# A change to a kernel

A Trainium2 kernel in raw Bass. Each change is traced through the code before it is run; then its result is given, and at the end why.

## The inputs

From the reference program:

~~~python
kernel_name = 'mk_conv_seq_d1_conv_nchw32_0fd8ea'
_drawn_inputs = setup_inputs
def setup_inputs(seed: int = 0):
    np.random.seed(seed)
    _w = jnp.asarray
    def _rec_inputs():
        import jax
        import jax.numpy as jnp
        _gk = jax.random.key(seed)
        x = -7.109e-05 + 0.9999 * jax.random.normal(jax.random.fold_in(_gk, 1), (8, 32, 512, 512), jnp.float32)
        return x
    x = _rec_inputs()
    def _L0_conv_setup():
        import jax, jax.numpy as jnp
        import numpy as np
        from jax import lax
        B, CIN, COUT, H, W, K, KS = (8, 32, 32, 512, 512, 4, 3)
        EPS = 1e-05
        key = jax.random.key(seed)
        ks = jax.random.split(key, 4)
        x = jax.random.normal(ks[0], (B, CIN, H, W), jnp.float32)
        kernels = jax.random.normal(ks[1], (K, COUT, CIN, KS, KS), jnp.float32) * 0.05
        w_att = jax.random.normal(ks[2], (K, CIN), jnp.float32) * 0.1
        b_att = jax.random.normal(ks[3], (K,), jnp.float32) * 0.01
        gamma = jnp.ones((COUT,), jnp.float32)
        beta = jnp.zeros((COUT,), jnp.float32)
        return {'x': x, 'kernels': kernels, 'w_att': w_att, 'b_att': b_att, 'gamma': gamma, 'beta': beta}
    _L0_conv_all = _L0_conv_setup()
    _L0_conv_in = {k: v for k, v in _L0_conv_all.items() if k in ('kernels', 'w_att', 'b_att', 'gamma', 'beta', )}
    del _L0_conv_all
    return {
        "x": x,
        "L0_conv_kernels": _L0_conv_in["kernels"],
        "L0_conv_w_att": _L0_conv_in["w_att"],
        "L0_conv_b_att": _L0_conv_in["b_att"],
        "L0_conv_gamma": _L0_conv_in["gamma"],
        "L0_conv_beta": _L0_conv_in["beta"],
    }
def setup_inputs(seed=0):
    import zlib
    import numpy as np
    out = dict(_drawn_inputs(seed))
    spreads = {'L0_conv_gamma': (1.0, 0.2), 'L0_conv_beta': (0.0, 0.1)}
    factors = {'L0_conv_w_att': 56.985, 'L0_conv_b_att': 4.224}
    for name, (base, spread) in spreads.items():
        noise = np.random.default_rng([zlib.crc32(name.encode()), seed]).standard_normal(out[name].shape)
        drawn = base * np.exp(spread * noise) if base else spread * noise
        out[name] = jnp.asarray(drawn.astype(out[name].dtype))
    for name, factor in factors.items():
        out[name] = (out[name] * factor).astype(out[name].dtype)
    return out
~~~

## The kernel

This version passes the check below. Parts that the changes do not touch are left out, as marked.

~~~python
from contextlib import ExitStack
import concourse.bass as bass
from concourse import mybir
ALU = mybir.AluOpType
ACT = mybir.ActivationFunctionType
AX_X = mybir.AxisListType.X
F32 = mybir.dt.float32
F32R = mybir.dt.float32r
P = 128
EPS = 1e-5
def dynamic_conv_batchnorm_relu(
    nc: bass.Bass,
# ... lines 13 to 19 left out
):
    B, CI, H, W = x.shape
    K, CO, _, KS, _ = kernels.shape
    assert (CI, CO, KS) == (32, 32, 3) and K * CO == P
    TAPS = KS + 1
# ... lines 25 to 35 stand in the diff
    RING_OUT = 3
    RING_IN = 4
    QUAD = 4
    UNITS = CO // QUAD
    ALL_UNITS = B * UNITS
    STRETCH = WIN * X
    UNIT = QUAD * FLAT
    HALVES = 2
    WARM = 16
    assert TILES % 2 == 0 and CI == TILES
    with ExitStack() as ctx:
        def sb(name, shape, dt=F32):
            return ctx.enter_context(nc.sbuf_tensor(name, shape, dt))
        def sem(name):
            return ctx.enter_context(nc.semaphore(name))
        PITCH = TILES * WIN * X + 1024
# ... lines 52 to 88 stand in the diff
        att = sb("att", [P, K])
        stats = sb("stats", [P, CHUNKS, 6])
        triples = sb("triples", [P, B + 1, 3])
        count = sb("count", [P, 1])
# ... lines 93 to 107 left out
        ps = ctx.enter_context(nc.psum_tensor("ps", [P, 8, BANK], F32))
# ... lines 109 to 111 left out
        x_loaded = [sem(f"x_loaded{i}") for i in range(2)]
# ... lines 113 to 115 left out
        half_loaded = {key: sem(f"half_loaded{key[0]}_{key[1]}") for key in early_half}
        out_written = [sem(f"out_written{i}") for i in range(RING_OUT)]
        tail_written = sem("tail_written")
        pool_summed = sem("pool_summed")
        last_summed = sem("last_summed")
        last_half_loaded = sem("last_half_loaded")
        zeros_set = sem("zeros_set")
# ... lines 123 to 128 stand in the diff
        taps_turned = sem("taps_turned")
        w_each_done = sem("w_each_done")
# ... lines 131 to 134 left out
        w_sum_chain = sem("w_sum_chain")
        w_head_ready = sem("w_head_ready")
# ... lines 137 to 147 stand in the diff
        aggr_done = sem("aggr_done")
        fin_chain = sem("fin_chain")
# ... lines 150 to 153 left out
        varsum_ready = sem("varsum_ready")
# ... lines 155 to 160 stand in the diff
            step(b, 0, 0)
            step(b, 1, 1)
            with eng.Fori(1, TILES // 2 - 1) as j:
                step(b, 2 * j, 0)
# ... lines 165 to 174 left out
        def fixed(v):
            return isinstance(v, int)
# ... lines 177 to 189 left out
        def writes_until(slot, n, half=0):
# ... lines 191 to 193 left out
        def _(sp):
            def load_channel(b, c, slot, signal):
                src = x[bass.ds(b, 1), bass.ds(c, 1), :, :].rearrange("b c (p h) w -> (b c p) (h w)", p=P)
                sp.dma_start(arena[:, slot, :], src).then_inc(signal, 16)
# ... lines 198 to 222 stand in the diff
                    load_channel(0, 4 * u + s, s, first_loaded[s])
            def raw_of(n, pieces):
                b, u = n // UNITS, n % UNITS
                i = b // (B // 2)
                src = raws[i][b - i * B // 2, QUAD * G * u:QUAD * G * (u + 1), 0:TILES * STRETCH]
                return src.rearrange("(c q) (t h x) -> c h t q x", c=QUAD, t=TILES, h=pieces)
            def read(n, only=None):
                slot = (n - 1) % RING_IN
                src = raw_of(n, 1)
                for c in range(QUAD) if only is None else [only]:
                    dst = read_tile[slot][c:P:QUAD, :].rearrange("p (q x) -> p q x", q=G)
                    sp.dma_start(dst, src[c, 0, :, :, :]).then_inc(read_loaded[slot], 16)
            def read_whole(n):
                slot = (n - 1) % RING_IN
                src = raw_of(n, 1)[:, 0, :, :, :].rearrange("c t q x -> t c q x")
                sp.dma_start(read_tile[slot].rearrange("p (q x) -> p q x", q=G), src).then_inc(read_loaded[slot], 16)
# ... lines 239 to 254 stand in the diff
                for c, s in channels:
                    sp.wait_ge(pool_summed, CI * (b + 1) + c - 1)
                    load_channel(b + 1, c, 2 + s, pool_loaded[s])
            def sample(b, i):
                if fixed(b) and b == B - 1:
# ... lines 260 to 270 left out
            def last_sample(b):
                early = [(0, 0, c) for c in range(QUAD)] + [(n, None, c) for n in (1, 2) for c in range(QUAD)]
                for t in range(TILES):
                    tile(b, t, t % 2, [])
# ... lines 275 to 280 stand in the diff
                        n, half, c = early[t - 2]
                        if half is None:
                            read(n, c)
# ... lines 284 to 290 stand in the diff
            read_half(4, 0)
            sp.wait_ge(pair_done, PAIRS * B * TILES)
            read_half(3, 1)
            read_half(4, 1)
            for i in range(2):
                sp.wait_ge(raw_written[i], 16 * B * TILES // 2)
            for n in range(1 + RING_IN, ALL_UNITS - 1):
                sp.wait_ge(normalised, steps_until(n - RING_IN + 1))
                read_whole(n)
            n = ALL_UNITS - 1
            sp.wait_ge(normalised, steps_until(n - RING_IN + 1))
            src = raw_of(n, HALVES)
            for half in range(HALVES):
                signal = last_half_loaded if half else read_loaded[(n - 1) % RING_IN]
                for c in range(QUAD):
                    dst = read_tile[(n - 1) % RING_IN][c:P:QUAD, :].rearrange("p (q h x) -> p h q x", q=G, h=HALVES)
                    sp.dma_start(dst[:, half, :, :], src[c, half, :, :, :]).then_inc(signal, 16)
            for slot in range(RING_OUT):
                sp.wait_ge(out_written[slot], 16 * writes_until(slot, ALL_UNITS - 2))
            sp.wait_ge(tail_written, 16 * TAIL_WRITES)
# ... lines 311 to 318 stand in the diff
            pool.wait_ge(consts_set, 2)
            nc.gpsimd.affine_select(out=ident[:, :], in_=ident[:, :], compare_op=ALU.not_equal, fill=1.0,
                                    base=0, pattern=[[-1, P]], channel_multiplier=1).then_inc(consts_set, 1)
            for off in range(G):
                pool.wait_ge(same_channel_set, 1 + off)
                nc.gpsimd.affine_select(out=same_channel[:, :, :], in_=same_channel[:, :, :],
# ... lines 325 to 338 stand in the diff
                nc.scalar.activation(arena[:, slot, :], arena[:, slot, :], ACT.Copy,
                                     accum_out=sums[:, bass.ds(c, 1)]).then_inc(pool_summed, 1)
            def sum_next(b, c, s):
                act.wait_ge(pool_loaded[s], 8 * (CI * (b - 1) + c - s) + 16)
                sum_channel(c, 2 + s)
            def exponentials(b):
# ... lines 345 to 366 stand in the diff
                nc.scalar.activation(raw_tile[:, slot, 4 * half:4 * half + 4, :].rearrange("p w c -> p (w c)"),
                                     ps[:, bank:bank + 2, :].rearrange("p a n -> p (a n)"),
                                     ACT.Copy).then_inc(raw_copied, 1)
            def write_raw(b, t, slot, i):
                act.wait_ge(raw_copied, PAIRS * (TILES * b + t) + PAIRS)
                dst = raws[i][bass.ds(b - i * B // 2, 1), :, bass.ds(WIN * X * t, WIN * X)]
                dst = dst.rearrange("b p x -> (b p) x")
                act.dma_start(dst, raw_tile[:, slot, :, :].rearrange("p w x -> p (w x)")).then_inc(raw_written[slot], 16)
            params = [(watt[:, :, :], w_att), (batt[:, :], b_att), (gam[:, :], gamma), (bet[:, :], beta)]
            for c in range(CI):
# ... lines 377 to 379 left out
                if c == 0:
                    act.dma_start(k_raw[:, :, :, :], kernels.rearrange("k o i u v -> (k o) i u v")).then_inc(kernels_loaded, 16)
                if 4 <= c < 4 + len(params):
                    to, of = params[c - 4]
                    act.dma_start(to, of.partition_broadcast(P)).then_inc(params_loaded, 16)
# ... lines 385 to 412 stand in the diff
                    copy_pair(n, 1, slot)
                    write_raw(b, t, slot, i)
            def pool_next(b, t, slot):
                if fixed(b) and b == B - 1:
                    return
                if fixed(t) and t == 0:
# ... lines 419 to 426 stand in the diff
            act.wait_ge(scale_ready, 2)
# ... lines 428 to 434 stand in the diff
                b, u = n // UNITS, n % UNITS
                return out[b, QUAD * u:QUAD * (u + 1), :, :].rearrange("c (t h k r) x -> h k t c (r x)", t=TILES, h=HALVES, k=parts)
            done = 0
            for n in range(ALL_UNITS):
                u = n % UNITS
                slot = (n - 1) % RING_IN
# ... lines 441 to 447 stand in the diff
                            act.wait_ge(read_loaded[slot], 16 * sum(reads_of(m) for m in range(1, n + 1) if (m - 1) % RING_IN == slot))
                        elif n == ALL_UNITS - 1:
                            act.wait_ge(last_half_loaded, 16 * QUAD)
                        if n == ALL_UNITS - 1:
                            act.wait_ge(normalised, steps_until(n))
# ... lines 453 to 459 stand in the diff
                    else:
                        out_slot = (HALVES * n + half) % RING_OUT
                        to = out_half[out_slot]
                        if HALVES * n + half >= RING_OUT:
                            act.wait_ge(out_written[out_slot], 16 * writes_until(out_slot, n, half))
# ... lines 465 to 467 left out
                    dst = rows_of(n, parts)
                    rows = WIN // 2 // parts
                    for k in range(parts):
# ... lines 471 to 478 left out
                        act.dma_start(dst[half, k, :, :, :], to[:, UNIT // 2 // parts * k:UNIT // 2 // parts * (k + 1)]).then_inc(
# ... lines 480 to 510 stand in the diff
                dve.wait_ge(pool_total, b + 1)
                nc.vector.tensor_scalar(pooled[:, :], ps[:, 3, 0:CI], 1.0 / (H * W), None,
                                        ALU.mult).then_inc(pool_total_read, 1)
                dve.wait_ge(pool_total_read, b + 1)
                nc.vector.tensor_tensor(prod[:, :, :], watt[:, :, :],
                                        pooled[:, :].unsqueeze(1).to_broadcast([P, K, CI]),
                                        ALU.mult).then_inc(att_chain, 1)
                dve.wait_ge(att_chain, k0 + 1)
                nc.vector.tensor_reduce(logit[:, :], prod[:, :, :], AX_X, ALU.add).then_inc(att_chain, 1)
                dve.wait_ge(att_chain, k0 + 2)
                nc.vector.tensor_tensor(logit[:, :], logit[:, :], batt[:, :], ALU.add).then_inc(att_chain, 1)
                dve.wait_ge(att_chain, k0 + 3)
                nc.vector.tensor_reduce(small[:, 2:3], logit[:, :], AX_X, ALU.max).then_inc(att_chain, 1)
                dve.wait_ge(att_chain, k0 + 4)
                nc.vector.tensor_scalar(small[:, 0:1], small[:, 2:3], -1.0, None, ALU.mult).then_inc(logits_ready, 1)
            def combine(b):
                k0 = W_SUM_STEPS * b
                dve.wait_ge(exp_ready, b + 1)
                nc.vector.reciprocal(small[:, 3:4], small[:, 1:2]).then_inc(w_sum_chain, 1)
                dve.wait_ge(w_sum_chain, k0 + 1)
                nc.vector.tensor_scalar(att[:, :], expo[:, :], small[:, 3:4], None, ALU.mult).then_inc(w_sum_chain, 1)
                if fixed(b) and b == 0:
                    dve.wait_ge(w_each_done, 1)
                for k in range(K):
                    one = w_each[:, k, :, :, :, :].rearrange("p s o r f -> p (s o r f)")
                    dve.wait_ge(w_sum_chain, k0 + 2 + k)
                    if k == 0:
                        last = nc.vector.tensor_scalar(w_sum[:, :], one, att[:, 0:1], None, ALU.mult)
                    else:
                        last = nc.vector.scalar_tensor_tensor(out=w_sum[:, :], in0=one, scalar=att[:, k:k + 1],
                                                              in1=w_sum[:, :], op0=ALU.mult, op1=ALU.add)
                    last.then_inc(w_sum_chain, 1)
            def split_w_rest(b):
                dve.wait_ge(w_head_ready, b + 1)
                if not fixed(b) or b > 0:
                    dve.wait_ge(pair_done, PAIRS * TILES * b)
# ... lines 547 to 566 stand in the diff
                    last = nc.vector.bn_stats(stats[:, bass.ds(4 * t + 2 * half + a, 1), :].rearrange("p o s -> p (o s)"),
                                              raw_tile[:, slot, 4 * half + 2 * a:4 * half + 2 * a + 2, :]
                                              .rearrange("p w c -> p (w c)"))
                last.then_inc(stats_done, 1)
# ... lines 571 to 587 left out
            for of, to in ((gam, unit_gamma), (bet, unit_beta)):
                for c in range(QUAD):
                    if c == 0:
                        last = nc.vector.tensor_scalar(to[:, :], of[:, 0:CO:QUAD], quarter_of[:, 0:1], None, ALU.mult)
                    else:
                        dve.wait_ge(affine_set, steps)
                        last = nc.vector.scalar_tensor_tensor(out=to[:, :], in0=of[:, c:CO:QUAD], scalar=quarter_of[:, c:c + 1],
                                                              in1=to[:, :], op0=ALU.mult, op1=ALU.add)
                    last.then_inc(affine_set, 1)
                    steps += 1
            dve.wait_ge(same_channel_set, 1 + G)
            nc.vector.tensor_reduce(unit_of[:, :], same_channel[:, :, 0].rearrange("p (u c) -> p u c", c=QUAD), AX_X,
                                    ALU.add).then_inc(affine_set, 1)
            nc.vector.tensor_reduce(row_quarter[:, :], same_channel[:, :, 0].rearrange("p (u c) -> p c u", c=QUAD), AX_X,
                                    ALU.add).then_inc(affine_set, 1)
# ... lines 603 to 639 stand in the diff
            pair_stats(B * TILES - 1, TILES - 1, 1, 1)
            aggregate(B, CHUNKS - 2, CHUNKS, PAIRS * TILES * B)
# ... lines 642 to 648 left out
            dve.wait_ge(affine_set, 2 * QUAD + 3)
# ... lines 650 to 667 left out
            link(nc.vector.tensor_tensor(square, unit_scale[:, :], mean, ALU.mult))
# ... lines 669 to 682 stand in the diff
                first = fixed(b) and b == 0
                last = nc.tensor.matmul(ps[:, 3, 0:CI], ones[:, :], sums[:, :], start=True, stop=not first)
                if first:
                    pe.wait_ge(last_summed, 1)
                    last = nc.tensor.matmul(ps[:, 3, CI - 1:CI], ones[:, :], last_sum[:, :], start=False, stop=True)
                last.then_inc(pool_total, 1)
# ... lines 689 to 750 stand in the diff
            pe.wait_ge(same_channel_set, 1 + G)
            pe.wait_ge(mean_ready, 1)
            pe.wait_ge(raw_copied, PAIRS * B * TILES)
            sel = same_channel[:, :, :].rearrange("p c g -> p (c g)")
            nc.tensor.matmul(ps[:, 0, 0:1], sel, total[:, 0:1], start=True, stop=True).then_inc(meansum_ready, 1)
# ... lines 756 to 775 left out
~~~

## The check

Each version is built for the chip and then run in the instruction-level simulator with its race detector on. The run must end, and the outputs must be finite and agree with the reference within bounds. A version can fail by a data race, a semaphore race, a deadlock, NaN or inf, wrong values, a read of memory that it has not written, or a refusal by the build. The simulator fills memory that was never written with NaN and refuses most reads of bytes that still belong to an earlier tile. The race detector takes semaphore waits and drains, with what follows from them, as order. Queue order serves between TensorE's matmuls and transposes, except in the row-tile case below; on another engine it does not order a compute instruction's write after an earlier compute instruction's read, whatever the distance. It also counts as data races, when nothing orders them, two engines on one PSUM bank and 32-partition quadrant, reads included; two matmuls from different row tiles of one tiling mode into one bank and quadrant; and two Pool instructions in which different Q7 cores both read or both write the same 16 partitions, the cores being counted from each operand's start partition. A wait on an engine's compute instruction covers its earlier compute instructions. Most reads of SBUF or PSUM bytes last written under another tensor's name are refused, padding included.

## Change 1, to the kernel above

~~~diff
--- before.py
+++ after.py
@@ -25,11 +25,10 @@
     X = W // 2
     WIN = 8
     TILES = H // (2 * WIN)
-    LOADED = WIN // 2 + 1
     PAIRS = 2
     G = P // CI
-    ROW = 2 * (X + 16)
-    ODD = X + 16
+    HALF = P // 2
+    QUARTER_ROWS = WIN // 2
     FLAT = H * W // P
     BANK = 512
     CHUNKS = TILES * 4
@@ -52,37 +51,49 @@
         raws = [nc.dram_tensor(f"raw_conv{i}", [B // 2, P, PITCH], F32, kind="Internal").ap() for i in range(2)]
         arena = sb("arena", [P, 4, FLAT])
         raw_tile = arena[:, 0:2, :].rearrange("p s (w c) -> p s w c", w=WIN)
-        x_tile = sb("x_tile", [P, 2, LOADED, W])
+        x_tile = sb("x_tile", [P, 2, QUARTER_ROWS, W])
+        x_top = sb("x_top", [HALF, W])
+        zeros = x_top[0:CI, :]
+        spread_x = sb("spread_x", [P, 2, WIN, X + 1])
         ahead = sb("ahead", [P, 2, UNIT])
-        head = sb("head", [P, 2, WIN + 1, ROW], F32R)
-        rest = sb("rest", [P, 2, WIN + 1, ROW], F32R)
+        head = sb("head", [P, 2, 2 * WIN + 1, X], F32R)
+        rest = sb("rest", [P, 2, 2 * WIN + 1, X], F32R)
         w_head = sb("w_head", [P, TAPS, P], F32R)
         w_rest = sb("w_rest", [P, TAPS, P], F32R)
-        w_sum = sb("w_sum", [P, TAPS * P])
         w_each = ahead[:, 1, 0:K * TAPS * CO * 4].rearrange("p (k s o r f) -> p k s o r f", k=K, s=TAPS, o=CO, r=2)
+        def by_row(flat):
+            return flat.rearrange("p (r y) -> p r y", r=2)
+        def rows_in(tensor, first, last):
+            return tensor[:, :, first:last, :].rearrange("p r w c -> p r (w c)").bitcast(F32)
         def as_unit(tensor):
-            flat = tensor[:, :, :, :].rearrange("p s w c -> p (s w c)").bitcast(F32)
-            return flat[:, 0:UNIT]
+            return tensor[:, :, :, :].rearrange("p r w c -> p (r w c)").bitcast(F32)[:, X:X + UNIT]
         read_tile = [ahead[:, 0, :], ahead[:, 1, :], as_unit(head), as_unit(rest)]
         flat_x = x_tile[:, :, :, :].rearrange("p s v x -> p (s v x)")
         out_half = [arena[:, 2 * i:2 * i + 2, :].rearrange("p s x -> p (s x)") for i in range(2)]
         out_half += [flat_x[:, 0:UNIT // 2]]
-        early_half = {(0, 0): arena[:, 2:4, :].rearrange("p s x -> p (s x)"), (0, 1): flat_x[:, 0:UNIT // 2]}
+        early_half = {(0, 0): arena[:, 2:4, :], (0, 1): by_row(flat_x)}
         for unit, tensor in ((3, head), (4, rest)):
             for half in range(2):
-                early_half[unit, half] = tensor[:, half, :, :].rearrange("p w c -> p (w c)").bitcast(F32)[:, 0:UNIT // 2]
+                early_half[unit, half] = rows_in(tensor, WIN * half, WIN * (half + 1))
         k_raw = ahead[:, 0, 0:CI * KS * KS].rearrange("p (i u v) -> p i u v", i=CI, u=KS)
-        k_rows = ahead[:, 0, FLAT:FLAT + 2 * KS * P].rearrange("p (r v g i) -> p r v g i", r=2, v=KS, g=G)
-        ident = ahead[:, 0, 2 * FLAT:2 * FLAT + P]
-        ones = sb("ones", [P, P])
+        PADDED = KS + 2
+        k_pad = ahead[:, 0, FLAT:FLAT + PADDED * PADDED * CI].rearrange("p (v u i) -> p v u i", v=PADDED, u=PADDED)
+        k_rows = ahead[:, 0, 3 * FLAT:3 * FLAT + 4 * PADDED * 2 * CI].rearrange("p (n v u i) -> p n v u i", n=4, v=PADDED, u=2)
+        in_ahead = [2 * FLAT]
+        def early_only(size):
+            in_ahead[0] += size
+            return ahead[:, 0, in_ahead[0] - size:in_ahead[0]]
+        ident = early_only(P)
+        ones = early_only(P)
+        w_sum = early_only(TAPS * P)
+        watt = early_only(K * CI).rearrange("p (k i) -> p k i", k=K)
+        prod = early_only(K * CI).rearrange("p (k i) -> p k i", k=K)
+        spread_top = early_only(X + 1)
         same_channel = sb("same_channel", [P, CO, G])
-        zeros = sb("zeros", [CI, W])
         sums = sb("sums", [P, CI])
         last_sum = sb("last_sum", [P, 1])
         pooled = sb("pooled", [P, CI])
-        watt = sb("watt", [P, K, CI])
         batt = sb("batt", [P, K])
-        prod = sb("prod", [P, K, CI])
         logit = sb("logit", [P, K])
         small = sb("small", [P, 4])
         expo = sb("expo", [P, K])
@@ -123,6 +134,7 @@
         consts_set = sem("consts_set")
         same_channel_set = sem("same_channel_set")
         buffers_set = sem("buffers_set")
+        k_pad_set = sem("k_pad_set")
         k_rows_set = sem("k_rows_set")
         quarter_of_set = sem("quarter_of_set")
         affine_set = sem("affine_set")
@@ -137,11 +149,14 @@
         w_rest_ready = sem("w_rest_ready")
         w_head_used = sem("w_head_used")
         att_chain = sem("att_chain")
+        top_loaded = sem("top_loaded")
+        first_spread = sem("first_spread")
+        x_spread = sem("x_spread")
         head_ready = sem("head_ready")
+        rest_unshifted = sem("rest_unshifted")
         rest_ready = sem("rest_ready")
-        odd_head_low_ready = sem("odd_head_low_ready")
-        odd_head_up_ready = sem("odd_head_up_ready")
-        odd_rest_ready = sem("odd_rest_ready")
+        top_ready = sem("top_ready")
+        first_bank_done = sem("first_bank_done")
         pair_done = sem("pair_done")
         raw_copied = sem("raw_copied")
         stats_done = sem("stats_done")
@@ -155,6 +170,7 @@
         sqrt_ready = sem("sqrt_ready")
         scale_ready = sem("scale_ready")
         normalised = sem("normalised")
+        WEIGHT_BLOCKS = [(d, a, ro, fo) for d in range(2) for a in range(2) for ro in range(2) for fo in range(2)]
         ATT_STEPS = 4
         W_SUM_STEPS = 2 + K
         def tiles_of_sample(eng, b, step):
@@ -198,25 +214,27 @@
             for c in range(4):
                 load_channel(0, c, c, first_loaded[c])
             def load_x(b, t, slot):
-                top, bottom = fixed(t) and t == 0, fixed(t) and t == TILES - 1
-                def rows(g, v0, v1):
-                    dst = x_tile[g * CI:(g + 1) * CI, slot, v0:v1, :]
-                    if (top and g == 0 and v0 == 0) or (bottom and g == 1 and v0 == LOADED - 1):
+                bottom = fixed(t) and t == TILES - 1
+                def rows(h, r, v0, v1):
+                    at = h * HALF + r * CI
+                    dst = x_tile[at:at + CI, slot, v0:v1, :]
+                    if bottom and h == 1 and r == 1 and v0 == QUARTER_ROWS - 1:
                         src = zeros[:, :].unsqueeze(1)
                     else:
-                        at = 2 * WIN * t + 4 * v0 - (4 if g == 0 else 0)
-                        src = x[bass.ds(b, 1), :, bass.ds(at, 4 * (v1 - v0)), :]
-                        src = src.rearrange("b c (v o) x -> (b c) v o x", o=4)[:, :, (g - 1) % 4, :]
+                        top_row = 2 * WIN * t + WIN * h + 2 * v0 + 2 * r
+                        src = x[bass.ds(b, 1), :, bass.ds(top_row, 2 * (v1 - v0)), :]
+                        src = src.rearrange("b c (v o) x -> (b c) v o x", o=2)[:, :, 1 - r, :]
                     sp.dma_start(dst, src).then_inc(x_loaded[slot], 16)
-                for v in range(0, LOADED - 1, 2):
-                    for g in (0, 2, 1, 3):
-                        if top and g == 0 and v == 0:
-                            rows(g, 0, 1)
-                            rows(g, 1, 2)
+                if fixed(t) and t == 0:
+                    src = x[bass.ds(b, 1), :, 0:1, :].rearrange("b c v x -> (b c) (v x)")
+                    sp.dma_start(x_top[CI:2 * CI, :], src).then_inc(top_loaded, 16)
+                for v in range(0, QUARTER_ROWS, 2):
+                    for h, r in ((0, 0), (1, 0), (0, 1), (1, 1)):
+                        if bottom and h == 1 and r == 1:
+                            rows(h, r, *((0, 3) if v == 0 else (3, 4)))
                         else:
-                            rows(g, v, v + 2)
-                for g in (0, 1):
-                    rows(g, LOADED - 1, LOADED)
+                            rows(h, r, v, v + 2)
+            load_x(0, 0, 0)
             with sp.Fori(1, CI // 4) as u:
                 for s in range(4):
                     sp.wait_ge(pool_summed, 4 * u + s - 3)
@@ -239,16 +257,17 @@
             def read_half(n, half, only=None):
                 src = raw_of(n, HALVES)
                 for c in range(QUAD) if only is None else [only]:
-                    dst = early_half[n, half][c:P:QUAD, :].rearrange("p (q x) -> p q x", q=G)
-                    sp.dma_start(dst, src[c, half, :, :, :]).then_inc(half_loaded[n, half], 16)
+                    dst = early_half[n, half][c:P:QUAD, :, :].rearrange("p r (f x) -> p r f x", f=2)
+                    for r in range(2):
+                        sp.dma_start(dst[:, r, :, :], src[c, half, :, 2 * r:2 * r + 2, :]).then_inc(half_loaded[n, half], 16)
             def tile(b, t, slot, channels):
                 n = TILES * b + t
                 if fixed(n) and n == 0:
-                    sp.wait_ge(zeros_set, 2)
-                if fixed(n) and n == 1:
-                    sp.wait_ge(last_summed, 1)
-                if not fixed(n) or n >= 2:
-                    sp.wait_ge(rest_ready, n - 1)
+                    return
+                if fixed(n) and n == 2:
+                    sp.wait_ge(first_spread, 1)
+                if not fixed(n) or n >= 3:
+                    sp.wait_ge(x_spread, n - 2)
                 load_x(b, t, slot)
                 if fixed(b) and b == B - 1:
                     return
@@ -275,6 +294,9 @@
                     if t == 2:
                         sp.wait_ge(pool_summed, CI * B)
                         sp.wait_ge(w_sum_chain, W_SUM_STEPS * B)
+                        sp.wait_ge(w_head_ready, B)
+                        sp.wait_ge(w_rest_ready, B)
+                        sp.wait_ge(rest_ready, TILES * (B - 1) + 1)
                         for i in range(2):
                             sp.wait_ge(raw_written[i], 16 * TILES // 2)
                     if 2 <= t < 2 + len(early):
@@ -284,7 +306,7 @@
                         else:
                             read_half(n, half, c)
             all_samples(sp, sample)
-            sp.wait_ge(rest_ready, B * TILES)
+            sp.wait_ge(x_spread, B * TILES - 1)
             read_half(0, 1)
             sp.wait_ge(pair_done, PAIRS * (B * TILES - 1))
             read_half(3, 0)
@@ -311,8 +333,7 @@
         @block.gpsimd
         def _(pool):
             nc.gpsimd.memset(zeros[:, :], 0.0).then_inc(zeros_set, 1)
-            nc.gpsimd.memset(x_tile[2 * CI:P, :, LOADED - 1, :], 0.0).then_inc(zeros_set, 1)
-            pool.wait_ge(zeros_set, 2)
+            pool.wait_ge(zeros_set, 1)
             nc.gpsimd.memset(ones[:, :], 1.0).then_inc(consts_set, 1)
             nc.gpsimd.memset(ident[:, :], 0.0).then_inc(consts_set, 1)
             nc.gpsimd.memset(same_channel[:, :, :], 0.0).then_inc(same_channel_set, 1)
@@ -325,14 +346,15 @@
                                         compare_op=ALU.not_equal, fill=1.0 / G, base=-off,
                                         pattern=[[-G, CO], [0, G]],
                                         channel_multiplier=1).then_inc(same_channel_set, 1)
-        def split_view(t, slot):
-            return t[:, slot, 0:WIN + 1:2, :].rearrange("p w (f c) -> p w f c", f=2)[:, :, :, 0:X]
-        def x_view(slot):
-            return x_tile[:, slot, :, :].rearrange("p w (c f) -> p w f c", f=2)
-        def upper_of_odd(t, slot):
-            return t[2 * CI:P, slot, 1:WIN:2, :], t[0:2 * CI, slot, 2:WIN + 1:2, :].bitcast(F32)
-        def lower_of_odd(t, slot):
-            return t[0:2 * CI, slot, 1:WIN:2, :], t[2 * CI:P, slot, 0:WIN:2, :].bitcast(F32)
+        def column_halves(tile):
+            return tile.rearrange("p v (c f) -> p f v c", f=2)
+        def spread_of(slot, h, f):
+            to = spread_x[f * HALF:(f + 1) * HALF, slot, QUARTER_ROWS * h:QUARTER_ROWS * (h + 1), f:f + X]
+            return to, column_halves(x_tile[h * HALF:(h + 1) * HALF, slot, :, :])[:, f, :, :]
+        def top_spread_of(f):
+            return spread_top[f * HALF:(f + 1) * HALF, f:f + X], x_top[:, :].rearrange("p (c f) -> p f c", f=2)[:, f, :]
+        def x_count(b, t, slot):
+            return TILES // 2 * 128 * b + 64 * (t - slot) + 128
         @block.scalar
         def _(act):
             def sum_channel(c, slot):
@@ -345,22 +367,27 @@
                 act.wait_ge(logits_ready, b + 1)
                 nc.scalar.activation(expo[:, :], logit[:, :], ACT.Exp, bias=small[:, 0:1],
                                      accum_out=small[:, 1:2]).then_inc(exp_ready, 1)
-            def split_head(b, t, slot):
+            def spread_rows(b, t, slot):
+                n = TILES * b + t
+                if not fixed(n) or n >= 2:
+                    act.wait_ge(rest_ready, n - 1)
+                if fixed(t) and t == 0:
+                    act.wait_ge(top_loaded, 16 * b + 16)
+                    for f in range(2):
+                        to, of = top_spread_of(f)
+                        nc.scalar.activation(to, of, ACT.Copy)
                 act.wait_ge(x_loaded[slot], x_count(b, t, slot))
-                nc.scalar.activation(split_view(head, slot), x_view(slot), ACT.Copy).then_inc(head_ready, 1)
-            def x_count(b, t, slot):
-                first = 16 if slot == 0 else 0
-                return (TILES // 2 * 160 + first) * b + 80 * (t - slot) + 160 + first
+                for h in range(2):
+                    for f in range(2):
+                        to, of = spread_of(slot, h, f)
+                        last = nc.scalar.activation(to, of, ACT.Copy)
+                last.then_inc(x_spread, 1)
             def split_w_head(b):
                 act.wait_ge(w_sum_chain, W_SUM_STEPS * (b + 1))
                 if not fixed(b) or b > 0:
                     act.wait_ge(w_head_used, b)
                 nc.scalar.activation(w_head[:, :, :].rearrange("p s m -> p (s m)"), w_sum[:, :],
                                      ACT.Copy).then_inc(w_head_ready, 1)
-            def copy_head(n, slot):
-                act.wait_ge(head_ready, n + 1)
-                to, of = lower_of_odd(head, slot)
-                nc.scalar.activation(to, of, ACT.Copy).then_inc(odd_head_low_ready, 1)
             def copy_pair(n, half, slot):
                 act.wait_ge(pair_done, PAIRS * n + half + 1)
                 bank = 4 * slot + 2 * half
@@ -385,28 +412,33 @@
             nc.scalar.activation(arena[:, 3, 0:FLAT // 2], arena[:, 3, 0:FLAT // 2], ACT.Copy,
                                  accum_out=sums[:, CI - 1:CI]).then_inc(pool_summed, 1)
             exponentials(0)
-            act.wait_ge(zeros_set, 2)
-            split_head(0, 0, 0)
+            act.wait_ge(x_loaded[1], x_count(0, 1, 1))
+            for f in range(2):
+                to, of = spread_of(1, 0, f)
+                nc.scalar.activation(to, of, ACT.Copy)
             split_w_head(0)
-            copy_head(0, 0)
+            for f in range(2):
+                to, of = spread_of(1, 1, f)
+                last = nc.scalar.activation(to, of, ACT.Copy)
+            last.then_inc(x_spread, 1)
             def step(b, t, slot, i):
                 n = TILES * b + t
                 other = 1 - slot
                 if not (fixed(t) and t == 0):
                     copy_pair(n - 1, 1, other)
                     write_raw(b, t - 1, other, i)
-                last = fixed(n) and n == B * TILES - 1
-                if not last:
-                    if fixed(t) and t == TILES - 1:
-                        split_head(b + 1, 0, other)
-                    else:
-                        split_head(b, t + 1, other)
-                    copy_head(n + 1, other)
+                if fixed(t) and t >= TILES - 2:
+                    if not (fixed(b) and b == B - 1):
+                        spread_rows(b + 1, slot, slot)
+                else:
+                    spread_rows(b, t + 2, slot)
                 pool_next(b, t, slot)
                 if not fixed(n) or n >= 2:
                     act.wait_ge(raw_written[slot], 8 * (n - slot))
                     act.wait_ge(stats_done, PAIRS * n - 2)
                 copy_pair(n, 0, slot)
+                if fixed(t) and t == TILES - 2 and not (fixed(b) and b == B - 1):
+                    exponentials(b + 1)
                 if fixed(t) and t == TILES - 1:
                     if not (fixed(b) and b == B - 1):
                         split_w_head(b + 1)
@@ -419,8 +451,6 @@
                     act.wait_ge(pool_total, b + 1)
                 for c, s in pooled_beside(t, slot):
                     sum_next(b + 1, c, s)
-                if fixed(t) and t == TILES - 2:
-                    exponentials(b + 1)
             all_samples(act, lambda b, i: tiles_of_sample(act, b, lambda b, t, slot: step(b, t, slot, i)))
             act.wait_ge(varsum_ready, 1)
             nc.scalar.activation(by_unit[:, 2, :], by_unit[:, 1, :], ACT.Sqrt).then_inc(sqrt_ready, 1)
@@ -428,7 +458,7 @@
             def natural(tensor):
                 return tensor.rearrange("p (w r c f) -> p f r w c", r=2, f=2, c=X)
             def planes(tensor, rows):
-                return tensor.rearrange("p (r f w x) -> p f r w x", r=2, f=2, w=rows)
+                return tensor.rearrange("p r (f w x) -> p f r w x", f=2, w=rows)
             for i in range(2):
                 act.wait_ge(raw_written[i], 16 * B * TILES // 2)
             def rows_of(n, parts):
@@ -441,7 +471,7 @@
                 tail = n - (ALL_UNITS - 2)
                 for half in range(HALVES):
                     if (n, half) in early_half:
-                        act.wait_ge(half_loaded[n, half], 16 * QUAD)
+                        act.wait_ge(half_loaded[n, half], 16 * 2 * QUAD)
                         source = planes(early_half[n, half], WIN // 2)
                     else:
                         if half == 0:
@@ -453,7 +483,7 @@
                             act.dma_start(rows_of(n - 1, 1)[half, 0, :, :, :],
                                           ahead[:, 0, UNIT // 2 * half:UNIT // 2 * (half + 1)]).then_inc(tail_written, 16)
                         rows = slice(WIN // 2 * half, WIN // 2 * (half + 1))
-                        source = planes(read_tile[slot], WIN)[:, :, :, rows, :]
+                        source = planes(by_row(read_tile[slot]), WIN)[:, :, :, rows, :]
                     if tail >= 0:
                         act.wait_ge(normalised, steps_until(n))
                         to = ahead[:, tail, UNIT // 2 * half:UNIT // 2 * (half + 1)]
@@ -480,31 +510,30 @@
                             tail_written if tail >= 0 else out_written[out_slot], 16)
         @block.vector
         def _(dve):
-            for t in (head, rest):
-                pads = t[:, :, :, :].rearrange("p s w (f c) -> p (s w) f c", f=2)[:, :, :, X:]
-                nc.vector.memset(pads.bitcast(F32), 0.0).then_inc(buffers_set, 1)
-            nc.vector.memset(w_each[:, :, :, :, :, :], 0.0).then_inc(buffers_set, 1)
-            nc.vector.memset(k_rows[:, :, :, :, :], 0.0).then_inc(k_rows_set, 1)
+            for of in (spread_x[:, :, :, :].rearrange("p s w c -> p (s w) c"), spread_top.unsqueeze(1)):
+                nc.vector.memset(of[0:HALF, :, X:X + 1], 0.0).then_inc(buffers_set, 1)
+                nc.vector.memset(of[HALF:P, :, 0:1], 0.0).then_inc(buffers_set, 1)
+            nc.vector.memset(k_pad[:, :, :, :], 0.0).then_inc(k_pad_set, 1)
             nc.vector.memset(triples[:, 0:B - 1, :], float(CHUNKS * BANK)).then_inc(buffers_set, 1)
             nc.vector.memset(triples[:, B - 1, :], float((CHUNKS - 2) * BANK)).then_inc(buffers_set, 1)
             nc.vector.memset(triples[:, B, :], float(2 * BANK)).then_inc(buffers_set, 1)
             dve.wait_ge(kernels_loaded, 16)
-            dve.wait_ge(k_rows_set, 1)
-            for ro in range(2):
-                nc.vector.tensor_copy(k_rows[:, ro, :, ro:ro + KS, :],
-                                      k_raw[:, :, :, :].rearrange("p i u v -> p v u i")).then_inc(k_rows_set, 1)
+            dve.wait_ge(k_pad_set, 1)
+            for v in range(KS):
+                nc.vector.tensor_copy(k_pad[:, KS - v, 1:1 + KS, :],
+                                      k_raw[:, :, :, v].rearrange("p i u -> p u i")).then_inc(k_pad_set, 1)
+            dve.wait_ge(k_pad_set, 1 + KS)
+            for u in range(4):
+                nc.vector.tensor_copy(k_rows[:, u, :, :, :], k_pad[:, :, u:u + 2, :]).then_inc(k_rows_set, 1)
             dve.wait_ge(consts_set, 3)
             for c in range(QUAD):
                 nc.vector.tensor_reduce(quarter_of[:, c:c + 1], ident[:, c:P:QUAD], AX_X,
                                         ALU.add).then_inc(quarter_of_set, 1)
             dve.wait_ge(taps_turned, 1)
-            dve.wait_ge(buffers_set, 6)
-            for ro in range(2):
-                for dx in range(KS):
-                    i = ro * KS + dx
-                    turned = ps[:, i // 4, (i % 4) * P:(i % 4 + 1) * P].rearrange("p (k o) -> p k o", k=K)
-                    for f in range(2):
-                        last = nc.vector.tensor_copy(w_each[:, :, dx + f, :, ro, f], turned)
+            dve.wait_ge(buffers_set, 7)
+            for i, (d, a, ro, fo) in enumerate(WEIGHT_BLOCKS):
+                turned = ps[:, i // 4, (i % 4) * P:(i % 4 + 1) * P].rearrange("p (k o) -> p k o", k=K)
+                last = nc.vector.tensor_copy(w_each[:, :, 2 * d + a, :, ro, fo], turned)
             last.then_inc(w_each_done, 1)
             def attention(b):
                 k0 = ATT_STEPS * b
@@ -547,20 +576,46 @@
                 nc.vector.tensor_tensor(w_rest[:, :, :].rearrange("p s m -> p (s m)"), w_sum[:, :],
                                         w_head[:, :, :].rearrange("p s m -> p (s m)").bitcast(F32),
                                         ALU.subtract).then_inc(w_rest_ready, 1)
-            def split_rest(n, slot):
+            def split_top():
+                head_top, rest_top = (t[:, :, 0, :] for t in (head, rest))
+                nc.vector.tensor_copy(head_top[:, 0, :], spread_top[:, 0:X])
+                nc.vector.tensor_copy(head_top[:, 1, :], spread_top[:, 1:X + 1]).then_inc(top_ready, 1)
+                def subtract(b):
+                    dve.wait_ge(top_ready, 3 * b + 1)
+                    for a in range(2):
+                        last = nc.vector.tensor_tensor(rest_top[:, a, :], spread_top[:, a:a + X],
+                                                       head_top[:, a, :].bitcast(F32), ALU.subtract).then_inc(top_ready, 1)
+                return subtract
+            def split_tile(b, t, slot):
+                n = TILES * b + t
+                rows = slice(WIN * slot + 1, WIN * slot + 1 + WIN)
+                first = fixed(t) and t == 0
+                if fixed(n) and n == 0:
+                    dve.wait_ge(first_spread, 1)
+                else:
+                    dve.wait_ge(x_spread, n)
+                if slot == 0 and not (fixed(n) and n == 0):
+                    dve.wait_ge(first_bank_done, n)
+                if slot == 1 and (not fixed(n) or n >= 2):
+                    dve.wait_ge(pair_done, PAIRS * (n - 1))
+                if first:
+                    subtract = split_top()
+                elif slot == 0:
+                    dve.wait_ge(rest_ready, n)
+                    for part in (head, rest):
+                        nc.vector.tensor_copy(part[:, :, 0, :], part[:, :, 2 * WIN, :].bitcast(F32))
+                plain, shifted = (spread_x[:, slot, :, a:a + X] for a in range(2))
+                nc.vector.tensor_copy(head[:, 0, rows, :], plain)
+                nc.vector.tensor_copy(head[:, 1, rows, :], shifted).then_inc(head_ready, 1)
+                if first:
+                    subtract(b)
                 dve.wait_ge(head_ready, n + 1)
-                nc.vector.tensor_tensor(split_view(rest, slot), x_view(slot), split_view(head, slot).bitcast(F32),
-                                        ALU.subtract).then_inc(rest_ready, 1)
-            def copy_odd(n, slot, new_kernel_of=None):
-                to, of = upper_of_odd(head, slot)
-                nc.vector.tensor_copy(to, of).then_inc(odd_head_up_ready, 1)
-                dve.wait_ge(rest_ready, n + 1)
-                to, of = lower_of_odd(rest, slot)
-                nc.vector.tensor_copy(to, of).then_inc(odd_rest_ready, 1)
-                if new_kernel_of is not None:
-                    split_w_rest(new_kernel_of)
-                to, of = upper_of_odd(rest, slot)
-                nc.vector.tensor_copy(to, of).then_inc(odd_rest_ready, 1)
+                nc.vector.tensor_tensor(rest[:, 0, rows, :], plain, head[:, 0, rows, :].bitcast(F32),
+                                        ALU.subtract).then_inc(rest_unshifted, 1)
+                nc.vector.tensor_tensor(rest[:, 1, rows, X - 1:X], shifted[:, :, X - 1:X], head[:, 1, rows, X - 1:X].bitcast(F32),
+                                        ALU.subtract)
+                dve.wait_ge(rest_unshifted, n + 1)
+                nc.vector.tensor_copy(rest[:, 1, rows, 0:X - 1], rest[:, 0, rows, 1:X].bitcast(F32)).then_inc(rest_ready, 1)
             def pair_stats(n, t, half, slot):
                 dve.wait_ge(raw_copied, PAIRS * n + half + 1)
                 for a in range(2):
@@ -603,37 +658,50 @@
             dve.wait_ge(affine_set, steps + 2)
             nc.vector.tensor_scalar(same_quarter[:, :, :], row_quarter[:, :].unsqueeze(1).to_broadcast([P, P // QUAD, QUAD]),
                                     float(G), None, ALU.mult).then_inc(affine_set, 1)
+            dve.wait_ge(zeros_set, 1)
+            dve.wait_ge(top_loaded, 16)
+            for f in range(2):
+                to, of = top_spread_of(f)
+                nc.vector.tensor_copy(to, of)
+            dve.wait_ge(x_loaded[0], x_count(0, 0, 0))
+            for h in range(2):
+                for f in range(2):
+                    to, of = spread_of(0, h, f)
+                    last = nc.vector.tensor_copy(to, of)
+            last.then_inc(first_spread, 1)
+            split_tile(0, 0, 0)
             dve.wait_ge(first_loaded[3], 4 * CI)
             nc.vector.tensor_reduce(last_sum[:, :], arena[:, 3, FLAT // 2:FLAT], AX_X, ALU.add).then_inc(last_summed, 1)
             dve.wait_ge(params_loaded, 16 * 4)
             attention(0)
             combine(0)
-            dve.wait_ge(head_ready, 1)
-            to, of = upper_of_odd(head, 0)
-            nc.vector.tensor_copy(to, of).then_inc(odd_head_up_ready, 1)
             split_w_rest(0)
-            split_rest(0, 0)
-            dve.wait_ge(rest_ready, 1)
-            for to, of in (lower_of_odd(rest, 0), upper_of_odd(rest, 0)):
-                nc.vector.tensor_copy(to, of).then_inc(odd_rest_ready, 1)
-            def step(b, t, slot):
+            def statistics(b, t, slot):
                 n = TILES * b + t
                 other = 1 - slot
-                last_sample = fixed(b) and b == B - 1
-                final = fixed(t) and t == TILES - 1
-                makes_kernel = fixed(t) and t == TILES - 2 and not last_sample
-                if makes_kernel:
-                    attention(b + 1)
-                if not (final and last_sample):
-                    split_rest(n + 1, other)
-                    copy_odd(n + 1, other, b + 1 if final else None)
-                if makes_kernel:
-                    combine(b + 1)
                 if not (fixed(t) and t == 0):
                     tile_stats(n - 1, t - 1, other)
                 elif not (fixed(b) and b == 0):
                     tile_stats(n - 1, TILES - 1, other)
                     aggregate(b - 1, 0, CHUNKS, PAIRS * TILES * b)
+            def step(b, t, slot):
+                other = 1 - slot
+                last_sample = fixed(b) and b == B - 1
+                final = fixed(t) and t == TILES - 1
+                if final:
+                    if not last_sample:
+                        split_tile(b + 1, 0, other)
+                        split_w_rest(b + 1)
+                    statistics(b, t, slot)
+                elif slot == 1:
+                    statistics(b, t, slot)
+                    split_tile(b, t + 1, other)
+                else:
+                    split_tile(b, t + 1, other)
+                    if fixed(t) and t == TILES - 2 and not last_sample:
+                        attention(b + 1)
+                        combine(b + 1)
+                    statistics(b, t, slot)
             all_samples(dve, lambda b, i: tiles_of_sample(dve, b, step))
             pair_stats(B * TILES - 1, TILES - 1, 0, 1)
             aggregate(B - 1, 0, CHUNKS - 2, PAIRS * TILES * B - 1)
@@ -669,14 +737,12 @@
             nc.vector.tensor_tensor(unit_shift[:, :], unit_beta[:, :], square, ALU.subtract).then_inc(scale_ready, 1)
         @block.tensor
         def _(pe):
-            pe.wait_ge(k_rows_set, 3)
+            pe.wait_ge(k_rows_set, 4)
             pe.wait_ge(consts_set, 3)
-            for ro in range(2):
-                for dx in range(KS):
-                    i = ro * KS + dx
-                    rows = k_rows[:, ro, dx, :, :].rearrange("p g i -> p (g i)")
-                    last = nc.tensor.matmul(ps[:, i // 4, (i % 4) * P:(i % 4 + 1) * P], rows, ident[:, :],
-                                            start=True, stop=True)
+            for i, (d, a, ro, fo) in enumerate(WEIGHT_BLOCKS):
+                v, u = (2 + fo, fo)[a], 2 * d - ro + 1
+                last = nc.tensor.matmul(ps[:, i // 4, (i % 4) * P:(i % 4 + 1) * P], k_rows[:, u, v:v + 2, :, :].rearrange("p v u i -> p (v u i)"),
+                                        ident[:, :], start=True, stop=True)
             last.then_inc(taps_turned, 1)
             def total_pool(b):
                 pe.wait_ge(pool_summed, CI * (b + 1))
@@ -689,62 +755,33 @@
             total_pool(0)
             for _ in range(WARM):
                 nc.tensor.matmul(ps[:, 7, 0:P], ones[:, :], ident[:, :], start=True, stop=True)
-            def first_tile():
-                pe.wait_ge(w_head_ready, 1)
-                pe.wait_ge(head_ready, 1)
-                for odd in range(2):
-                    if odd:
-                        pe.wait_ge(odd_head_low_ready, 1)
-                        pe.wait_ge(odd_head_up_ready, 1)
-                    for bank in range(4):
-                        for s in range(TAPS):
-                            at = (ODD - 1, 0, ODD, 1)[s]
-                            nc.tensor.matmul(ps[:, bank, X * odd:X * (odd + 1)], w_head[:, s, :],
-                                             head[:, 0, 2 * bank + odd, at:at + X], start=(odd == 0 and s == 0), stop=False)
-                for i, (w, part) in ((1, (w_rest, head)), (2, (w_head, rest))):
-                    if i == 1:
-                        pe.wait_ge(w_rest_ready, 1)
-                    if i == 2:
-                        pe.wait_ge(odd_rest_ready, 2)
-                    for bank in range(4):
-                        for s in range(TAPS):
-                            at = (ODD - 1, 0, ODD, 1)[s]
-                            last = nc.tensor.matmul(ps[:, bank, :], w[:, s, :], part[:, 0, 2 * bank:2 * bank + 2, at:at + X],
-                                                    start=False, stop=(i == 2 and s == TAPS - 1))
-                        if i == 2 and bank % 2:
-                            last.then_inc(pair_done, 1)
             def step(b, t, slot):
                 n = TILES * b + t
-                if fixed(n) and n == 0:
-                    first_tile()
-                    return
                 if not fixed(n) or n >= 2:
                     pe.wait_ge(raw_copied, PAIRS * n - 2)
                 if fixed(t) and t == 0:
                     pe.wait_ge(w_head_ready, b + 1)
                 pools = fixed(t) and t == TILES - 2 and not (fixed(b) and b == B - 1)
-                pe.wait_ge(odd_head_low_ready, n + 1)
-                pe.wait_ge(odd_head_up_ready, n + 1)
+                pe.wait_ge(head_ready, n + 1)
                 for bank in range(4):
                     if bank == 1 and pools:
                         total_pool(b + 1)
                     if bank == 3 and pools:
                         pe.wait_ge(pool_total_read, b + 2)
-                    products = ((w_head, head), (w_rest, head), (w_head, rest))
-                    if bank > 0:
-                        products = ((w_head, head), (w_head, rest), (w_rest, head))
-                    for i, (w, part) in enumerate(products):
-                        if i == 1 and bank == 0 and fixed(t) and t == 0:
+                    for i, (w, part) in enumerate(((w_head, head), (w_head, rest), (w_rest, head))):
+                        if i == 1 and bank == 0:
+                            pe.wait_ge(rest_ready, n + 1)
+                        if i == 2 and bank == 0 and fixed(t) and t == 0:
                             pe.wait_ge(w_rest_ready, b + 1)
-                        if i == 2 and bank == 0:
-                            pe.wait_ge(odd_rest_ready, 2 * n + 2)
                         for s in range(TAPS):
-                            at = (ODD - 1, 0, ODD, 1)[s]
+                            row = WIN * slot + 2 * bank + s // 2
                             last = nc.tensor.matmul(ps[:, 4 * slot + bank, :], w[:, s, :],
-                                                    part[:, slot, 2 * bank:2 * bank + 2, at:at + X],
+                                                    part[:, s % 2, row:row + 2, :].rearrange("p w c -> p (w c)"),
                                                     start=(i == 0 and s == 0), stop=(i == 2 and s == TAPS - 1))
                         if i == 1 and bank == 3 and fixed(t) and t == TILES - 1:
                             last.then_inc(w_head_used, 1)
+                    if bank == 0:
+                        last.then_inc(first_bank_done, 1)
                     if bank % 2:
                         last.then_inc(pair_done, 1)
             all_samples(pe, lambda b, i: tiles_of_sample(pe, b, step))
~~~

### Trace

Step 1. The hunks, in order.
- Constants: LOADED, ROW and ODD go; HALF=64 and QUARTER_ROWS=4 come.
- Buffers: x_tile shrinks; x_top, spread_x and a 17-row head/rest come; zeros becomes `x_top[0:CI, :]`; ones, w_sum, watt and prod move into `ahead[:, 0]`, where ident already was; spread_top and k_pad are new.
- Semaphores: k_pad_set, top_loaded, first_spread, x_spread, rest_unshifted, top_ready and first_bank_done come; the odd_* ones go. WEIGHT_BLOCKS has 16 entries.
- SP: new load_x and early `load_x(0, 0, 0)`; read_half is in two parts; tile waits change; last-sample waits are added.
- Pool: one zeros memset.
- Act: spread_rows replaces split_head and copy_head; exponentials moves.
- DVE: new memsets, k_pad, 16 turned copies into w_each, split_top and split_tile, reordered step.
- PE: 16 tap transposes fill `ps[:, i // 4, ...]`, banks 0 to 3; first_tile goes; the products read the 17-row planes.

Step 2. Space. head and rest lose 2 x 4352 bytes, x_tile 4096, zeros 2048, w_sum 2048, ones, watt and prod 1536; spread_x adds 2*8*257*4 = 16448 and x_top 2048. The net is +64 bytes. In `ahead[:, 0]` (8192 floats): k_raw ends at 288, k_pad at 2848, the early_only pieces run 4096 to 5377, k_rows 6144 to 7424. Nothing overlaps.

Step 3. Do the loads count right? Two v trips times four groups give 8 DMAs, 128 per tile. x_count for t-slot=0, 2, 30 gives 128, 256, 2048, and the next sample starts at 2048. The bottom tile still has two loads for h=1, r=1. For (0,3) at t=31 the rows start at 506 and pick 506, 508, 510; row 512 is zeros. The DMA of zeros needs the Pool memset: SP waits `first_spread` at n=2, and DVE waited `zeros_set` before it. Covered.

Step 4. Does SP overwrite x_tile or x_top early? For n=3 it waits x_spread 1, which is tile 1, same slot; for n it waits n-2. The top copies on Act precede the x_spread increment of their tile, so x_top is free as well.

Step 5. Is the weight arithmetic right? Even columns sit at 0..255, odd ones at 1..256. For a=0 a position x holds columns 2x and 2x-1; for a=1, 2x+2 and 2x+1. With fo, the taps are 1-fo, -fo, 3-fo, 2-fo; k_pad holds tap v at 3-v, and `(2 + fo, fo)[a]` gives 2+fo, 3+fo, fo, fo+1, which matches. Rows: plane row j holds image rows 2j-1 and 2j; tap 2d-ro+r is stored one higher, equal to u+r. Values agree.

Step 6. The 17-row planes. Slot 0 writes rows 1 to 8, slot 1 rows 9 to 16; slot 1 bank 0 also reads row 8. Split of n even waits `first_bank_done` n, so tile n-1 bank 0 and all of tile n-2 are past. Split of n odd waits pair_done 2(n-1), tile n-2. Row 16 is read by DVE into row 0 before slot 1 rewrites it; DVE's wait `head_ready, n + 1` in the earlier split covers that read. spread_x is rewritten after `rest_ready, n - 1`, tile n-2. These orders hold.

Step 7. Sample turn, for a cycle. At t=30 DVE splits tile 31 (x_spread from Act's step 29), then attention; PE's bank 1 runs total_pool, fed by Act's pool_next, which comes before Act's copy_pair(30, 0). Bank 3 waits pool_total_read from attention. exponentials follows copy_pair(30, 0), needing only bank 1. At t=31 split_w_rest(b+1) needs PE's tile 31, which needs raw copies of tile 29 and the split already made. No cycle appears.

Step 8. Late reads into `ahead`. At t=2 of the last sample SP waits w_sum_chain, w_head_ready, w_rest_ready and `rest_ready, TILES * (B - 1) + 1`, so w_sum and spread_top are past; ones was read before pool_total, which w_sum_chain follows. half_loaded gets 2*QUAD increments, and Act waits `16 * 2 * QUAD`. buffers_set reaches 4+3 = 7.

Step 9. PSUM in the prologue. Blocks i=12..15 now go to `ps[:, 3, ...]`, all 512 columns. DVE waits taps_turned 1 and reads all 16 with `nc.vector.tensor_copy(w_each[:, :, 2 * d + a, :, ro, fo], turned)`, block 12 being columns 0 to 127 of bank 3. The end is signalled by w_each_done.

Next on PE is total_pool(0): `pe.wait_ge(pool_summed, CI * (b + 1))`, then `matmul(ps[:, 3, 0:CI], ones..., start=True...)`. Columns 0 to 31 of bank 3 are the ones DVE reads for block 12. Before the change the six blocks stayed in banks 0 and 1.

Does pool_summed 32 imply the DVE copies? It is incremented by Act's channel sums over arena, which wait on SP's loads; those loads, after the first four, wait on pool_summed itself. Act's printed prologue issues k_raw and parameter DMAs and waits on nothing of DVE before `exponentials(0)`, which comes after the last pool_summed. `last_summed` does come from DVE after the copies, yet PE waits for it only between the first and second matmul. w_each_done is waited on by DVE alone in combine. Lines 377 to 379 of Act's loop are left out; nothing printed suggests a DVE wait there.

So the write of bank 3 and the DVE read of bank 3 have no order. In time the 32 channel loads probably end long after the copies, but that is distance, not order. The Trainium skill's PSUM page asks that engines be semaphore-guarded by bank and quadrant, because the hardware does not arbitrate.

Step 10. Other prologue PSUM use: WARM writes bank 7, free of blocks. Tile 0 writes banks 0 to 3 after w_head_ready, which follows combine(0) and so w_each_done. Those are ordered; only total_pool(0)'s first matmul stands open.

Step 11. Weighing. Arithmetic, counts, aliasing and the sample turn close. One fault remains: PE's first pool matmul overwrites columns of bank 3 which DVE reads as turned weights, without a semaphore between. It is present on every schedule for a detector that goes by waits, and early in the run. The forecast is a data race; the doubt is the unseen three lines.

Verdict before the run: it fails with a data race (chance of passing: 8 in 100).

### Result

The version failed with a data race.

~~~text
RaceCondition: Single-core race (core 0)
WRITE(arena) without proper synchronization with prior op READ(arena) which is DVE instruction #62, but this WRITE is only synchronized with DVE instructions through #0. The current op is SDMA packets on HWDGE queue of SP (qSPDynamicHW) engines 0,1,2,3,4,5,6,7,8,9,10,11,12,13,14,15 (#50 on engine 0).
Prior Instruction I-3690 : DVE TensorReduce wait:S[first_loaded3]>=128 out=[dt.float32@last_sum_set:[[1, 128], [1, 1]]] in=[dt.float32@arena_set+7168:[[8192, 128], [1, 1024]]] op=AluOpType.add axis=AxisListType.X  update:S[last_summed]++1
Current Instruction I-121 :  SP DMACopy wait:S[pool_summed]>=32 out=[dt.float32@arena_set+6144:[[8192, 128], [1, 2048]]] in=[dt.float32@in_x_dram_set+8650752:[[2048, 128], [1, 2048]]] queue=qSPDynamicHW mode=Copy oob_is_err=True cce_op=AluOpType.bypass single_packet=False ant_dge_precooked=True  update:S[pool_loaded1]+=16
~~~

## Trying a fix

SP's load of sample 1, channel 1 (8650752 = 8388608 + 262144) writes arena slot 3 after only `pool_summed` >= 32. DVE #62 reads columns 1024 to 2047 of that slot for `last_sum`. Act's 32 sums cover only the first half of the final channel, so they do not order that read. `last_summed` does; the change deleted SP's wait for it at tile 1. A repair can restore that wait before the channel loop; tile 1 is where it stood, and later loads inherit it. Another missing order stands in `total_pool(0)`: its first matmul overwrites bank 3, columns 0 to 31, while DVE's copy of block 12 is unordered, as step 9 found. The sixteen blocks brought bank 3 in. `w_each_done` before that matmul covers every copy.

~~~diff
--- before.py
+++ after.py
@@ -265,4 +265,6 @@
                 if fixed(n) and n == 0:
                     return
+                if fixed(n) and n == 1:
+                    sp.wait_ge(last_summed, 1)
                 if fixed(n) and n == 2:
                     sp.wait_ge(first_spread, 1)
@@ -748,4 +750,6 @@
                 pe.wait_ge(pool_summed, CI * (b + 1))
                 first = fixed(b) and b == 0
+                if first:
+                    pe.wait_ge(w_each_done, 1)
                 last = nc.tensor.matmul(ps[:, 3, 0:CI], ones[:, :], sums[:, :], start=True, stop=not first)
                 if first:
~~~

SP gets DVE's read before it reloads slot 3, and PE gets all sixteen copies before it writes bank 3. DVE reaches `last_summed` with loads already issued and needs nothing of tile 1; `w_each_done` needs only `taps_turned` from PE. So neither wait should close a cycle, and both counts are 1 with no space added. The remaining risk is a later fault hidden until now, such as the sample turn with its left-out channel schedule. Chance of passing: 83 in 100.

The patched version passed the check.

The first wait orders the reported pair and so cures the arena fault; the pass shows that the two waits together close no cycle. No chip ran the patched version. Standing before `load_x(b, t, slot)`, the first wait also holds tile 1's x load, which never touches arena: an overlap given up, as in the kernel before the change. After `load_x` would suffice. The `w_each_done` hunk, right by the code, was not tested alone.

## Why change 1 failed

The check decides: between SP's queue and DVE, only waits, drains and what follows from them are order. Before the change SP waited at tile 1, and DVE's bank copies stayed in banks 0 and 1. On a chip, by the Trainium skill's architecture page, unsynchronised concurrent access to the same memory is a real hazard; an early refill would corrupt `last_sum` (not run).

The trace in hindsight. The outcome was reached by a wrong cause. The trace blamed the bank 3 matmul, which the message does not name. Step 1 passed over the deleted wait with "tile waits change", and no later step tested the slot 3 refill.

Step 11 is false: "One fault remains". At least the arena race stands besides.

Step 9's bank 3 fault is likely real: nothing printed orders block 12's copy before total_pool(0). It leaned on the left-out Act lines, and neither run settles it, since the patched version mends both places at once. The recounted sums in steps 2, 3 and 8 hold.

To carry over. When a change deletes a semaphore wait from a DMA queue's loop, list every later write on that queue the wait held back, and check that the waits which remain, with what follows from them, together cover every earlier access to the bytes written, including one by a second engine that reads only half of the buffer.
